# A change to a kernel

A Trainium2 kernel in raw Bass. Each change is traced through the code before it is run; then its result is given, and at the end why.

## The inputs

From the reference program:

~~~python
kernel_name = 'mk_seq_postln_d2_jaxref_r2_342a64'
~~~

The reference program's inputs, by name, type and shape:

~~~text
L0_attn_x: float32 [8, 1024, 512]
L0_attn_Wq: float32 [512, 128]
L0_attn_bq: float32 [128]
L0_attn_Wk: float32 [512, 128]
L0_attn_bk: float32 [128]
L0_attn_Wv: float32 [512, 128]
L0_attn_bv: float32 [128]
L0_attn_Wa: float32 [512, 1]
L0_attn_ba: float32 [1]
L0_attn_Wb: float32 [512, 1]
L0_attn_bb: float32 [1]
L0_attn_Wg: float32 [512, 128]
L0_attn_bg: float32 [128]
L0_attn_Wo: float32 [128, 512]
L0_attn_bo: float32 [512]
L0_ffn_qweights: int32 [6, 512, 512]
L0_ffn_scales: float32 [6, 512, 32]
L0_ffn_biases: float32 [6, 512]
L0_ffn_lora_a: float32 [6, 32, 512]
L0_ffn_lora_b: float32 [6, 512, 32]
L0_ffn_ln_gamma: float32 [3, 512]
L0_ffn_ln_beta: float32 [3, 512]
L1_attn_Wq: float32 [512, 512]
L1_attn_Wkv: float32 [512, 128]
L1_attn_Wk: float32 [128, 512]
L1_attn_Wv: float32 [128, 0]
L1_attn_Wo: float32 [512, 512]
L1_attn_q_g: float32 [32]
L1_attn_k_g: float32 [32]
L1_ffn_U1: float32 [512, 128]
L1_ffn_V1: float32 [128, 2048]
L1_ffn_b1: float32 [2048]
L1_ffn_U2: float32 [2048, 128]
L1_ffn_V2: float32 [128, 512]
L1_ffn_b2: float32 [512]
~~~

## The kernel

This version passes the check below. Parts that the changes do not touch are left out, as marked.

~~~python
import math
from contextlib import ExitStack
import concourse.bass as bass
from concourse import mybir
F32 = mybir.dt.float32
F32R = mybir.dt.float32r
I32 = mybir.dt.int32
U8 = mybir.dt.uint8
ALU = mybir.AluOpType
ACT = mybir.ActivationFunctionType
P = 128
LN_EPS = 1e-5
# ... lines 13 to 22 left out
def as_f32(ap):
    return ap.bitcast(F32)
ASKED = {}
# ... lines 26 to 29 left out
    kept = KeptInSbuf(nc, w, x1.shape)
# ... lines 31 to 33 left out
    x1, w_quantised, x3, kept = ASKED["quantised"]
# ... lines 35 to 37 left out
def size_of(shape, dt=F32):
    return -(-math.prod(shape[1:]) * 4 // 32) * 32
class KeptInSbuf:
    def __init__(self, nc, w, shape):
        batches, _, dim = shape
        self.LAYERS, self.KT, self.R = w["lora_b"].shape[0], dim // P, 512
# ... lines 44 to 47 left out
        self.W_at = [self.base + l * layer for l in range(self.LAYERS)]
        self.W_hi = [placed(nc, f"kept_W_hi{l}", tile, F32R, at) for l, at in enumerate(self.W_at)]
        self.W_lo = [placed(nc, f"kept_W_lo{l}", tile, F32R, at + layer // 2) for l, at in enumerate(self.W_at)]
        self.W_raw = [placed(nc, f"kept_W_raw{l}", tile, F32, self.W_at[l] + layer // 2) for l in range(0, self.LAYERS, 2)]
        at = self.small_at = self.base + self.LAYERS * layer
# ... lines 53 to 60 left out
        self.b_all_at = at
        self.b_all = placed(nc, "kept_b_all", [P, len(self.BIAS_LAYERS), dim], F32, at)
        at += size_of([P, len(self.BIAS_LAYERS), dim])
# ... lines 64 to 69 stand in the diff
    KT = dim // P
    GB = 4
    GROUPS = batches // GB
    CHUNKS = steps // P
    LEVELS = P.bit_length() - 1
    KV = 2 * width + 2
    COLS = KV + 2 * width
# ... lines 77 to 81 left out
    QLAYERS, QKT, RANK = kept.LAYERS, kept.KT, q["lora_b"].shape[2]
    QGROUPS = q["scales"].shape[2]
    QUANT_STEP = 7.5
    STACK = 3 * RANK
    EARLY = 4
    assert QKT == KT == 4 and QLAYERS == 6 and GROUPS == 2 and STACK <= P
    with nc.cleanup_on_exit(), ExitStack() as ctx:
        at_of = {}
        def lay(at, entries, limit=None):
            made = []
            for name, shape, dt in entries:
                at_of[name] = at
                made.append(placed(nc, f"delta_{name}", shape, dt, at))
                at += size_of(shape)
            assert limit is None or at <= limit, (name, at, limit)
            lay.end = at
            return made
        def sem(name):
            return nc.alloc_semaphore(name=f"delta_{name}")
        wide_tile, column = [P, GB, P], [P, GB]
        W_at = kept.W_at + [kept.small_at]
        both, kvab_tile = [P, 2, GB, P], [P, GB, KV]
        gate, khat, kvab, DT, A, qkA, qkT, XZ, S, x_in, x_res = ([None] * GROUPS for _ in range(11))
# ... lines 105 to 108 left out
        qkT[0], XZ[0], S[0], A[0], diag = lay(W_at[1], [
            ("qkT0", both, F32), ("XZ0", four_slots, F32), ("S0", [P, GB, 2, P], F32), ("A0", wide_tile, F32), ("diag", wide_tile, F32)], W_at[2])
# ... lines 111 to 115 left out
        w_lo, xT_hi, xT_lo, A[1], DT[1], UT = lay(W_at[4], [
            ("w_lo", [P, KT, COLS], F32R), ("xT_hi", [P, GB, KT, P], F32R), ("xT_lo", [P, GB, KT, P], F32R), ("A1", wide_tile, F32), ("DT1", wide_tile, F32),
            ("UT", wide_tile, F32)], W_at[6])
# ... lines 119 to 141 stand in the diff
        la_st_late, la_late, lbT_late = lay(at_of["qkT1"], [("la_st_late", half, F32), ("la_late", half, F32R), ("lbT_late", half, F32R)], at_of["qkA1"])
# ... lines 143 to 148 stand in the diff
        p_pj = [bank("p_pj0"), bank("p_pj1")]
        p_small = bank("p_small")
        p_wide = bank("p_wide")
        p_pair = [bank("p_pair0"), bank("p_pair1")]
# ... lines 153 to 189 left out
        s_ = {n: sem(n) for n in names}
        prep_names = """scale_in unit_done small_in b_all_in lb_in la_early_in la_late_in x_first lb_hi_done lb_lo_done la_hi_done la_lo_done lbT_ps lbT_done
            dequant_done rows_used wT_ps w_mean_done W_hi_done W_lo_done""".split()
        w_ = {n: sem(f"weights_{n}") for n in prep_names}
        q_in = [sem(f"weights_q_in{l}") for l in range(QLAYERS)]
# ... lines 195 to 223 left out
        def dequants(*tiles):
            return [("dequant", tile, 0) for tile in tiles]
        def with_more(more):
            order = []
            for piece in ORDER:
                order += [piece] + more.get(piece, [])
            return order
# ... lines 231 to 252 left out
        at = ORDER_LAST.index(("g", 5, 0)) + 1
        ORDER_LAST[at:at] = LATE_GATE
        def tail(text):
            units = ((CHUNKS - 1, 1), (CHUNKS - 1, 0))
            order = []
            for word in text.split():
                what, *i = word.rstrip("'").split(".")
                i = tuple(int(v) for v in i)
                order.append((what, i if len(i) > 1 else i[0] if i else 0, units[word.count("'")]))
# ... lines 262 to 272 stand in the diff
        LATE_BANKS = (p_tr[0], p_tr[1], p_wide, p_pair[0])
        RING_BANK = [EARLY_BANKS[n % 4] if n < EARLY_PIECES else LATE_BANKS[(n - EARLY_PIECES) % 4] for n in range(len(RING))]
        def ring_bank(*piece):
            return RING_BANK[RING.index(piece)]
        def ring_read(eng, bank, pieces):
            for n in reversed(range(pieces)):
                if RING_BANK[n] is bank:
                    what, i = RING[n]
# ... lines 281 to 298 left out
        def run(eng, pieces):
            def preparation(*rounds, order=ORDER):
                for what, i, behind in order:
                    if what in pieces and behind < len(rounds):
                        pieces[what](*rounds[behind], i)
            preparation((0, 0))
            preparation((0, 1), (0, 0))
            with eng.Fori(1, CHUNKS - 1) as c:
                preparation((c, 0), (c - 1, 1), (c - 1, 0))
                preparation((c, 1), (c, 0), (c - 1, 1))
            preparation((CHUNKS - 1, 0), (CHUNKS - 2, 1), (CHUNKS - 2, 0), order=ORDER_PREVIOUS)
            preparation((CHUNKS - 1, 1), (CHUNKS - 1, 0), (CHUNKS - 2, 1), order=ORDER_LAST)
            for what, i, unit in TAIL:
                if what in pieces:
                    pieces[what](*unit, i)
        @block.sync
        def _(sp):
# ... lines 316 to 332 left out
            def load(c, g):
                wait(sp, s_["xT_ps"], GB * (GROUPS * c + g - 1))
                sp.dma_start(x_in[g][:, :, :], rows(x, c, g)).then_inc(x_in_dma[g], 16)
            def load_residual(c, g):
                sp.dma_start(x_res[g][:, :, :], rows(x, c, g)).then_inc(x_res_dma[g], 16)
            with sp.Fori(0, CHUNKS - 2) as c:
                for g in range(GROUPS):
                    load(c + 1, g)
                for g in range(GROUPS):
# ... lines 342 to 348 stand in the diff
            sp.wait_ge(s_["w_hi_done"], 2)
            sp.wait_ge(s_["w_lo_done"], 2)
# ... lines 351 to 353 left out
            sp.wait_ge(s_["xT_ps"], GB * (GROUPS * CHUNKS - 1))
# ... lines 355 to 362 left out
            sp.wait_ge(s_["g_ps"], GROUPS * CHUNKS)
# ... lines 364 to 366 left out
            sp.wait_ge(s_["inverse_ps"], 2 * GROUPS * CHUNKS)
            for i, l in enumerate(kept.BIAS_LAYERS):
                sp.dma_start(kept.b_all[:, i, :], q["biases"][l:l + 1, :].to_broadcast([P, dim])).then_inc(w_["b_all_in"], 16)
            sp.wait_ge(s_["PT_ps"], GROUPS * CHUNKS)
# ... lines 371 to 388 stand in the diff
        def _(pool):
            nc.gpsimd.memset(minus_half[:, :], -0.5).then_inc(s_["filled"], 1)
            nc.gpsimd.memset(eps[:, :], LN_EPS).then_inc(s_["filled"], 1)
            nc.gpsimd.memset(nought[:, :], 0.0).then_inc(s_["filled"], 1)
# ... lines 393 to 432 left out
                nc.gpsimd.tensor_tensor(ogT_lo[:, :, :], og[:, :, :], as_f32(ogT_hi[:, :, :]), ALU.subtract).then_inc(s_["ogT_lo_done"], 1)
# ... lines 434 to 442 left out
                nc.gpsimd.tensor_tensor(shift[:, s:s + 1], minus_mean[:, s:s + 1], rstd[:, s:s + 1], ALU.mult).then_inc(s_["shift_done"], 1)
            def residual(s):
                def piece(c, g, _):
                    if s == 0:
                        pool.wait_ge(x_res_dma[g], 16 * c + 16)
                    nc.gpsimd.tensor_tensor(x_res[g][:, s, :], x_res[g][:, s, :], bo_all[:, :], ALU.add).then_inc(s_["res_done"], 1)
                return piece
            pool.wait_ge(s_["bo_in"], 16)
            def lb_lo(c, g, _):
                pool.wait_ge(w_["lb_hi_done"], 3)
                nc.gpsimd.tensor_tensor(lb3[:, :, 2, :], lb[:, :, :], as_f32(lb3[:, :, 0, :]), ALU.subtract).then_inc(w_["lb_lo_done"], 1)
            def la_lo(c, g, l):
                pool.wait_ge(w_["la_hi_done"], l + 1)
                if l >= 1:
                    pool.wait_ge(w_["lb_lo_done"], 1)
                pool.wait_ge(s_["shift_done"], GB * (GROUPS * CHUNKS - 2) + 1 + l // 2 if l < EARLY else GB * GROUPS * CHUNKS)
                la = of_layer(la_early, la_late, l)[A_LO, :]
                nc.gpsimd.tensor_tensor(la, of_layer(la_st_early, la_st_late, l)[A_LO, :], as_f32(la), ALU.subtract).then_inc(w_["la_lo_done"], 1)
                pool.wait_ge(w_["la_lo_done"], l + 1)
            run(pool, {"KS": residual(0), "U": residual(1), "PT": residual(2), "S": residual(3), "xT": identity, "root": root, "diag": diag_, "part": part, "kA": kA, "qA": qA, "ogT": ogT, "stats": stats_,
                       "lb_lo": lb_lo, "la_lo": la_lo})
        @block.scalar
        def _(act):
            for name, cols in (("Wk", K_OF), ("Wv", V_OF), ("Wq", Q_OF), ("Wg", G_OF)):
                act.dma_start(w_st[:, :, cols], w[name].rearrange("(k p) c -> p k c", p=P)).then_inc(s_["w_in"], 16)
            for j, name in enumerate(("Wa", "Wb")):
                at = AB_OF.start + j
                act.dma_start(w_st[:, :, at:at + 1], w[name].rearrange("(k p) c -> p k c", p=P), allow_slow_non_contiguous=True).then_inc(s_["w_in"], 16)
# ... lines 471 to 556 left out
            def tile(c, g, i):
                l, j = i
                act.wait_ge(w_["wT_ps"], KT * l + j + 1)
                if l % 2 == 0:
                    n = KT * (l // 2) + j
                    nc.scalar.activation(kept.W_raw[l // 2][:, j, :], ring_bank("tile", i)[:, :], ACT.Copy, scale=-1.0 / dim,
                                         accum_out=w_mean[:, n:n + 1]).then_inc(w_["w_mean_done"], 1)
                    act.wait_ge(w_["w_mean_done"], n + 1)
                    nc.scalar.activation(kept.W_hi[l][:, j, :], ring_bank("tile", i)[:, :], ACT.Identity, bias=w_mean[:, n:n + 1]).then_inc(w_["W_hi_done"], 1)
                else:
                    nc.scalar.activation(kept.W_hi[l][:, j, :], ring_bank("tile", i)[:, :], ACT.Copy).then_inc(w_["W_hi_done"], 1)
# ... lines 568 to 570 left out
        def _(dve):
# ... lines 572 to 675 left out
            def stats_(c, g, s):
                n = GROUPS * c + g
                dve.wait_ge(z_done[s], n + 1)
                nc.vector.bn_stats(stats[:, s, :], z[:, s, :]).then_inc(s_["stats_done"], 1)
                wait_apart(dve, s_["stats_done"], GB * n + s + 1, settled)
                nc.vector.bn_aggr(mv[:, s, :], stats[:, s, :]).then_inc(s_["mv_done"], 1)
            def unit_(c, g, _):
                dve.wait_ge(w_["scale_in"], 16)
                nc.vector.tensor_scalar(scale[:, :, :, :], scale[:, :, :, :], 1.0 / QUANT_STEP, None, ALU.mult).then_inc(w_["unit_done"], 1)
                dve.wait_ge(w_["unit_done"], 1)
# ... lines 686 to 692 stand in the diff
                l, j = i
                dve.wait_ge(w_["W_hi_done"], KT * l + j + 1)
                if l % 2 == 0:
                    n = KT * (l // 2) + j
                    nc.vector.scalar_tensor_tensor(kept.W_lo[l][:, j, :], ring_bank("tile", i)[:, :], w_mean[:, n:n + 1], as_f32(kept.W_hi[l][:, j, :]),
                                                   ALU.add, ALU.subtract).then_inc(w_["W_lo_done"], 1)
                else:
                    nc.vector.tensor_tensor(kept.W_lo[l][:, j, :], ring_bank("tile", i)[:, :], as_f32(kept.W_hi[l][:, j, :]), ALU.subtract).then_inc(w_["W_lo_done"], 1)
# ... lines 701 to 703 left out
        def _(pe):
            pe.wait_ge(s_["consts_in"], 16)
            pe.wait_ge(s_["filled"], FILLED)
            mm = nc.tensor.matmul
            for i in range(2):
                mm(p_pj[i][:, :], ident, ident4[:, :, :].rearrange("p s n -> p (s n)"), start=True, stop=True).then_inc(s_["bank_written"], 1)
            def xT(c, g, s):
# ... lines 711 to 904 left out
            def lbT_(c, g, l):
# ... lines 906 to 909 left out
                    last = nc.tensor.transpose(ring_bank("lbT", l)[0:STACK, k * P:(k + 1) * P], as_f32(lb3[:, KT * l + k, :, :]).rearrange("p c r -> p (c r)"), ident)
                last.then_inc(w_["lbT_ps"], 1)
            def tile(c, g, i):
                l, j = i
                if j == 0:
                    pe.wait_ge(w_["dequant_done"], KT * l + KT)
# ... lines 916 to 922 stand in the diff
                    pe.wait_ge(w_["la_lo_done"], l + 1)
# ... lines 924 to 936 stand in the diff
    LAYERS = kept.LAYERS
    BLOCKS = LAYERS // 2
    R = kept.R
    RT = R // P
    STREAMS = 2
    STEPS = chunk_steps // P
    assert dim == 512 and RT == KT == 4 and STREAMS * RT == batches and BLOCKS == 3
    with nc.cleanup_on_exit(), ExitStack() as ctx:
        at = [kept.free_at]
        def sb(name, shape, dt=F32):
            made = placed(nc, f"quant_{name}", shape, dt, at[0])
            at[0] += size_of(shape)
            return made
        def sem(name):
            return nc.alloc_semaphore(name=f"quant_{name}")
        banks = [ctx.enter_context(nc.psum_tensor(f"quant_bank{i}", [P, 512], F32)) for i in range(8)]
        W_hi, W_lo, x_in, b_all, b_col, gamma, beta = kept.W_hi, kept.W_lo, kept.x_in, kept.b_all, kept.b_col, kept.gamma, kept.beta
        ident = kept.ident4[:, 0, :]
        def per_stream(name, shape, dt=F32):
            return [sb(f"{name}{m}", shape, dt) for m in range(STREAMS)]
        x_in_dma = [sem(f"x_in_dma_{m}") for m in range(STREAMS)]
        y_in_dma = [sem(f"y_in_dma_{m}") for m in range(STREAMS)]
# ... lines 959 to 970 stand in the diff
        var = per_stream("var", [P, RT])
        rstd = per_stream("rstd", [P, RT])
        up_var = per_stream("up_var", [P, RT])
        up_rstd = per_stream("up_rstd", [P, RT])
        minus_half = sb("minus_half", [P, RT])
        rstd_row = sb("rstd_row", [P, R])
        b_mean = sb("b_mean", [P, BLOCKS])
        b_mid = sb("b_mid", [P, BLOCKS, KT])
        b_root = sb("b_root", [P, BLOCKS, KT])
        names = """x_out xT_ps h_part h_hi_done h_lo_done h_biased lin_ps sq_done part_done sum_done sum_ps up_var_done up_rstd_done spread_ps row_done normed
# ... lines 981 to 990 stand in the diff
        KS = range(KT)
        FIRST_KS, LAST_K = range(KT - 1), range(KT - 1, KT)
        def several(what, m, b, parts, behind=0):
            return [(what, m, b, i, behind) for i in parts]
        def one(what, m, b, behind=0):
# ... lines 996 to 998 left out
        def pe_between(what, m, b, behind, norm, entering=()):
# ... lines 1000 to 1002 left out
        def pe_order():
            order = pe_between("leave", 0, LAST, 1, (1, LAST, 1), several("enter", 0, 0, KS)) + pe_up(0, 0)
# ... lines 1005 to 1011 left out
        def act_down(m, b, n, a):
            order = several("square", n, a, (3,)) + several("high", m, b, (0,)) + one("spread", n, a) + several("high", m, b, (1,)) + several("gelu", n, a, (0, 1))
# ... lines 1014 to 1016 left out
        def act_order():
            order = act_leave(0, 1, LAST, 1) + act_up(0, 0) + act_leave(1, 0, 0, 0) + act_up(1, 0)
            for b in range(LAST):
                order += act_down(0, b, 1, b) + act_up(0, b + 1) + act_down(1, b, 0, b + 1) + act_up(1, b + 1)
            return order
        def dve_leave(m, n, a, late):
            order = one("total", n, a, late) + one("spread", n, a, late) + several("leave", m, LAST, (0,), 1) + several("normed", n, a, KS, late)
            order += several("leave", m, LAST, (1,), 1) + several("enter", m, 0, (0, 1, 2)) + several("leave", m, LAST, (2,), 1) + several("enter", m, 0, (3,))
            return order + several("low", n, a, KS, late) + several("leave", m, LAST, (3,), 1)
        def dve_down(m, b, n, a):
            order = one("total", n, a) + one("spread", n, a)
# ... lines 1028 to 1031 left out
        def dve_order():
            order = dve_leave(0, 1, LAST, 1) + several("part", 0, 0, (1, 2)) + dve_leave(1, 0, 0, 0) + several("part", 1, 0, (1, 2))
            for b in range(LAST):
                order += dve_down(0, b, 1, b) + several("part", 0, b + 1, (1, 2)) + dve_down(1, b, 0, b + 1) + several("part", 1, b + 1, (1, 2))
            return order
        def pool_order():
            order = one("spread", 1, LAST, 1) + several("leave", 0, LAST, range(RT), 1) + one("spread", 0, 0) + several("leave", 1, LAST, range(RT), 1)
# ... lines 1039 to 1047 stand in the diff
                for what, m, b, i, behind in order:
                    if what in stages:
                        stages[what](t - behind, m, b, i)
            for what, m, b, i, behind in order:
                if behind and what in stages and (what, m) != ("leave", 1):
                    stages[what](STEPS - 1, m, b, i)
            for word in closing.split():
                what, _, i = word.partition(".")
                i = int(i or 0)
                if what == "leave":
# ... lines 1058 to 1063 stand in the diff
        assert len(PRODUCTS) % len(lin) == 0
        lin_of = {piece[:4]: lin[n % len(lin)] for n, piece in enumerate(PRODUCTS)}
        def lin_free(eng, t, *piece):
            n = [p[:4] for p in PRODUCTS].index(piece) - len(lin)
            what, m, b, i, behind = PRODUCTS[n]
            t = t + PRODUCTS[n + len(lin)][4] - behind - (n < 0)
            signal, count = {"down": ("h_part", KT * ((BLOCKS - 1) * t + b) + i + 1), "leave": ("z_done", RT * t + i + 1)}[what]
            wait(eng, S[m][signal], count)
        last_leaves = [shared] + [lin_of["leave", 1, LAST, r] for r in range(1, RT)]
# ... lines 1073 to 1079 stand in the diff
            return x_in[m][:, k, :]
        def ahead(t, m):
            return isinstance(t, int) and (t, m) == (0, 1)
# ... lines 1083 to 1115 left out
        def _(pool):
# ... lines 1117 to 1119 left out
            def spread(t, m, b, _):
# ... lines 1121 to 1123 left out
                nc.gpsimd.tensor_tensor(up_rstd[m][:, :], up_var[m][:, :], minus_half[:, :], ALU.pow).then_inc(s["up_rstd_done"], 1)
            def leave(t, m, b, r):
                s = S[m]
                n = RT * t + r + 1
                c = slice(r, r + 1)
                wait_apart(pool, s["mv_done"], n, (filled, 1))
# ... lines 1130 to 1142 stand in the diff
                act.wait_ge(b_done, 2 * BLOCKS)
                nc.scalar.activation(b_root[:, :, :], b_mid[:, :, :], ACT.Copy, scale=ROOT).then_inc(b_done, 1)
                act.wait_ge(b_done, 2 * BLOCKS + 1)
            def enter(t, m, b, k):
                s = S[m]
                act.wait_ge(s["xT_ps"], KT * t + k + 1)
                nc.scalar.activation(h_hi[m][:, k, :], enters_in(t, m)[k][:, :], ACT.Copy).then_inc(s["h_hi_done"], 1)
                if isinstance(t, int) and (t, m, k) == (0, 1, KT - 1):
                    centred_biases()
            def square(t, m, b, j):
# ... lines 1153 to 1155 left out
            def spread(t, m, b, _):
# ... lines 1157 to 1160 left out
            def gelu(t, m, b, k):
# ... lines 1162 to 1164 left out
                nc.scalar.activation(y[m][:, k, :], y[m][:, k, :], ACT.Gelu, bias=beta[:, b, k:k + 1], scale=gamma[:, b, k:k + 1]).then_inc(s["gelu_done"], 1)
            def high(t, m, b, k):
# ... lines 1167 to 1170 left out
                    act.wait_ge(s["h_part"], KT * ((BLOCKS - 1) * t + b) + k + 1)
                nc.scalar.activation(h_hi[m][:, k, :], h(m, k), ACT.Copy).then_inc(s["h_hi_done"], 1)
            def biased(t, m, b, k):
# ... lines 1174 to 1182 stand in the diff
            dve.wait_ge(filled, 1)
            def split_h(t, m, at, k, src):
                s = S[m]
                dve.wait_ge(s["h_hi_done"], KT * (BLOCKS * t + at) + k + 1)
                nc.vector.tensor_tensor(h_lo[m][:, k, :], src, as_f32(h_hi[m][:, k, :]), ALU.subtract).then_inc(s["h_lo_done"], 1)
            def enter(t, m, b, k):
# ... lines 1189 to 1191 left out
            def part(t, m, b, j):
# ... lines 1193 to 1197 left out
            def total(t, m, b, _):
# ... lines 1199 to 1203 left out
            def spread(t, m, b, _):
# ... lines 1205 to 1215 left out
                nc.vector.scalar_tensor_tensor(y[m][:, j, :], tr[j][:, :], b_mid[:, b, j:j + 1], rstd_row[:, :], ALU.add, ALU.mult).then_inc(s["normed"], 1)
# ... lines 1217 to 1225 left out
                nc.vector.scalar_tensor_tensor(h(m, k), lin_of["down", m, b, k][:, :], b_col[:, 2 * b + 1, k:k + 1], old, ALU.add, ALU.add).then_inc(s["h_part"], 1)
# ... lines 1227 to 1229 left out
            def split(t, m, b, k):
# ... lines 1231 to 1237 left out
            def leave(t, m, b, r):
# ... lines 1239 to 1242 left out
                nc.vector.tensor_tensor(y[m][:, r, :], lin_of["leave", m, b, r][:, :], y[m][:, r, :], ALU.add).then_inc(s["z_done"], 1)
                dve.wait_ge(s["z_done"], RT * t + r + 1)
                row_stats(t, m, r, y[m][:, r, :])
                for e in ([r - 1] if r else []) + ([r] if r == RT - 1 else []):
                    n = RT * t + e + 1
                    dve.wait_ge(s["mv_done"], n)
# ... lines 1249 to 1257 stand in the diff
            mm = nc.tensor.matmul
            def parts_of(i):
# ... lines 1260 to 1262 left out
            def enter(t, m, b, k):
# ... lines 1264 to 1273 left out
            def up(t, m, b, i):
# ... lines 1275 to 1289 left out
            def total(t, m, b, _):
# ... lines 1291 to 1297 left out
            def spread(t, m, b, _):
# ... lines 1299 to 1303 left out
            def down(t, m, b, i):
                s = S[m]
                j, ks = parts_of(i)
                out = lin_of["down", m, b, j][:, :]
                cols = slice(j * P, (j + 1) * P)
# ... lines 1309 to 1315 stand in the diff
                    mm(out, W_hi[2 * b + 1][:, k, cols], g_hi[m][:, k, :], start=k == 0, stop=False)
                    mm(out, W_lo[2 * b + 1][:, k, cols], g_hi[m][:, k, :], start=False, stop=False)
# ... lines 1318 to 1320 left out
            def leave(t, m, b, i):
# ... lines 1322 to 1331 left out
                for k in ks:
                    if r == 0:
                        pe.wait_ge(s["g_lo_done"], KT * (BLOCKS * t + b) + k + 1)
                    mm(out, g_hi[m][:, k, span], W_hi[2 * b + 1][:, k, :], start=False, stop=False, skip_group_check=True)
                    mm(out, g_hi[m][:, k, span], W_lo[2 * b + 1][:, k, :], start=False, stop=False, skip_group_check=True)
# ... lines 1337 to 1345 stand in the diff
    KT = dim // P
    HIDDEN = w["V1"].shape[1]
    FT = HIDDEN // P
    R = kept.R
    RT = R // P
    STEPS = batches * chunk_steps // R
    LAG = 3
    RING = LAG + 1
# ... lines 1354 to 1359 left out
    def sem(name):
        return sem_of(f"mlp_{name}")
    def lay(at, entries, limit):
        made = []
        for name, shape, dt in entries:
            made.append(placed(nc, f"mlp_{name}", shape, dt, at))
            at += size_of(shape)
        assert at <= limit, (name, at, limit)
        return made
    shapes = {"U1": [P, KT, P], "V1": [P, HIDDEN], "U2": [P, FT, P], "V2": [P, dim]}
    tile = [P, RT, dim]
    W_at = kept.W_at
    w_st, w_hi, w_lo = {}, {}, {}
# ... lines 1373 to 1376 left out
    w_lo["U2"], w_hi["U1"], w_lo["U1"], w_hi["V2"], w_lo["V2"] = lay(W_at[3], [
        ("U2_lo", shapes["U2"], F32R), ("U1_hi", shapes["U1"], F32R), ("U1_lo", shapes["U1"], F32R), ("V2_hi", shapes["V2"], F32R),
        ("V2_lo", shapes["V2"], F32R)], W_at[4])
# ... lines 1380 to 1393 stand in the diff
    names = """w_hi_done U1_lo V1_lo U2_lo V2_lo b1_in b2_in res_done filled xT_ps xT_hi_done xT_lo_done p_ps p_hi_done p_lo_done
        h_ps gelu_done g_lo_done g_used q_hi_done q_lo_done z_ps z_done stats_done mv_done
        veps_done rstd_done x_done""".split()
    s_ = {n: sem(n) for n in names}
    x_in_dma, x_res_dma, x_out = [[sem(f"{n}{i}") for i in range(2)] for n in ("x_in_dma", "x_res_dma", "x_out")]
    w_in = {n: sem(f"{n}_in") for n in shapes}
# ... lines 1400 to 1582 left out
        mm = nc.tensor.matmul
# ... lines 1584 to 1627 left out
                    sem, before = dead["lin"]
# ... lines 1629 to 1670 left out
def kernel(**inputs):
# ... lines 1672 to 1680 left out
    x1 = nc.dram_tensor("x1_d", shape, F32, kind="Internal").ap()
    x3 = nc.dram_tensor("x3_d", shape, F32, kind="Internal").ap()
# ... lines 1683 to 1690 left out
~~~

## The check

Each version is built for the chip and then run in the instruction-level simulator with its race detector on. The run must end, and the outputs must be finite and agree with the reference within bounds. A version can fail by a data race, a semaphore race, a deadlock, NaN or inf, wrong values, a read of memory that it has not written, or a refusal by the build. The simulator fills memory that was never written with NaN and refuses most reads of bytes that still belong to an earlier tile.

## Change 1, to the kernel above

~~~diff
--- before.py
+++ after.py
@@ -64,6 +64,9 @@
         self.x_in_at = at
         self.x_in = [placed(nc, f"kept_x_in{m}", tile, F32, at + m * size_of(tile)) for m in range(2)]
         self.free_at = at + 2 * size_of(tile)
+    def take_preparation(self, at_of, rows_of, scale, w_mean, factors_of, step, groups):
+        self.rows_of, self.scale, self.w_mean, self.factors_of, self.QUANT_STEP, self.QGROUPS = rows_of, scale, w_mean, factors_of, step, groups
+        self.rows_at, self.spare_at, self.late_factors_at, self.worked_at = at_of["x_in1"], at_of["la_st_late"], at_of["la_late"], at_of["qkA1"]
 def delta_rule_and_weights(nc, x, w, consts, masks, x1, q, kept):
     batches, steps, dim = x.shape
     width = w["Wq"].shape[1]
@@ -119,23 +122,25 @@
         mask, wo_st, sq = lay(kept.b_all_at, [("mask", [P, LEVELS, P], I32), ("wo_st", [P, dim], F32), ("sq", [P, P], F32)], kept.x_in_at)
         gate[1], khat[1], kvab[1], PT, S[1] = lay(kept.x_in_at, [
             ("gate1", wide_tile, F32), ("khat1", wide_tile, F32), ("kvab1", kvab_tile, F32), ("PT", wide_tile, F32), ("S1", [P, GB, 2, P], F32)], kept.free_at)
-        (w_st, x_in[0], x_in[1], w_hi, qkT[1], XZ[1], bR, wU, qkA[1], og, ogT_hi, ogT_lo, z, x_res[0], x_res[1], wo_hi, wo_lo,
-         scale, ss, ss_floor, rn, ab, stats, mv, veps, rstd, minus_half, eps, b_qg, minus_mean, shift, nought, w_mean) = lay(kept.free_at, [
-            ("w_st", [P, KT, COLS], F32), ("x_in0", [P, GB, dim], F32), ("x_in1", [P, GB, dim], F32), ("w_hi", [P, KT, COLS], F32R),
+        (x_in[1], x_in[0], w_st, w_hi, scale, w_mean, qkT[1], XZ[1], bR, wU, qkA[1], og, ogT_hi, ogT_lo, z, x_res[0], x_res[1], wo_hi, wo_lo,
+         ss, ss_floor, rn, ab, stats, mv, veps, rstd, minus_half, eps, b_qg, minus_mean, shift, nought) = lay(kept.free_at, [
+            ("x_in1", [P, GB, dim], F32), ("x_in0", [P, GB, dim], F32), ("w_st", [P, KT, COLS], F32), ("w_hi", [P, KT, COLS], F32R),
+            ("scale", [P, QLAYERS, KT, QGROUPS], F32), ("w_mean", [P, QLAYERS // 2 * KT], F32),
             ("qkT1", both, F32), ("XZ1", four_slots, F32), ("bR", wide_tile, F32), ("wU", wide_tile, F32), ("qkA1", both, F32),
             ("og", wide_tile, F32), ("ogT_hi", wide_tile, F32R), ("ogT_lo", wide_tile, F32R),
             ("z", [P, GB, dim], F32), ("x_res0", [P, GB, dim], F32), ("x_res1", [P, GB, dim], F32), ("wo_hi", [P, dim], F32R), ("wo_lo", [P, dim], F32R),
-            ("scale", [P, QLAYERS, KT, QGROUPS], F32),
             ("ss", column, F32), ("ss_floor", column, F32), ("rn", column, F32), ("ab", [P, GB, 2], F32),
             ("stats", [P, GB, 6], F32), ("mv", [P, GB, 2], F32), ("veps", column, F32), ("rstd", column, F32),
-            ("minus_half", column, F32), ("eps", column, F32), ("b_qg", [P, 2], F32), ("minus_mean", column, F32), ("shift", column, F32), ("nought", column, F32), ("w_mean", [P, QLAYERS // 2 * KT], F32)], nc.sbuf_usable_end)
+            ("minus_half", column, F32), ("eps", column, F32), ("b_qg", [P, 2], F32), ("minus_mean", column, F32), ("shift", column, F32), ("nought", column, F32)], nc.sbuf_usable_end)
         mask_f32, = lay(at_of["z"], [("mask_f32", [P, LEVELS, P], F32)], at_of["x_res0"])
         ident4 = kept.ident4
         ident = ident4[:, 0, :]
         level_L, = lay(at_of["wo_st"], [("level_L", [P, PAIRS, P], F32)], at_of["sq"])
         L += [level_L] * (LEVELS - 2)
         rows_of = lay(at_of["w_st"], [("rows0", [P, KT, dim], F32)]) + lay(at_of["x_in0"], [("rows1", [P, KT, dim], F32)])
+        rows0 = rows_of[0]
         rows_of += lay(at_of["x_in1"], [("rows2", [P, KT, dim], F32)]) + lay(at_of["w_hi"], [("rows3", [P, KT, dim], F32)])
+        rows_of += lay(W_at[5] + size_of([P, KT, dim]), [("rows4", [P, KT, dim], F32)], W_at[6]) + [rows0]
         half = [STACK, EARLY, dim]
         la_early, lbT_early, la_st_early = lay(at_of["w_lo"], [("la_early", half, F32R), ("lbT_early", half, F32R), ("la_st_early", half, F32)], at_of["A1"])
         half = [STACK, QLAYERS - EARLY, dim]
@@ -143,6 +148,7 @@
         def of_layer(early, late, l):
             return early[:, l, :] if l < EARLY else late[:, l - EARLY, :]
         A_LO = slice(RANK, 2 * RANK)
+        kept.take_preparation(at_of, rows_of, scale, w_mean, lambda l: (of_layer(la_early, la_late, l), of_layer(lbT_early, lbT_late, l)), QUANT_STEP, QGROUPS)
         def bank(name):
             return ctx.enter_context(nc.psum_tensor(f"delta_{name}", [P, 512], F32))
         p_tr = [bank("p_tr0"), bank("p_tr1")]
@@ -262,11 +268,9 @@
             return order
         TAIL = tail("""
             stats.2' lbT.0 stats.3' lbT.1 U wU tile.0.0 norm.2' norm.3' lbT.2 PT low.0.0 tile.0.1 S new_S.0 new_S.1 low.0.1 tile.0.2 O low.0.2 tile.0.3 lbT.3 low.0.3
-            ogT dequant.3.1 tile.1.0 low.1.0 attn.0 tile.1.1 attn.1 z.0 stats.0 low.1.1 tile.1.2 z.1 attn.2 low.1.2 stats.1 norm.0 tile.1.3 attn.3 z.2 low.1.3
-            tile.2.0 stats.2 norm.1 z.3 low.2.0 tile.2.1 stats.3 norm.2 low.2.1 tile.2.2 la_hi.4 la_lo.4 dequant.3.2 norm.3 low.2.2 tile.2.3 la_hi.5 la_lo.5
-            dequant.3.3 lbT.4 low.2.3 tile.3.0 dequant.4.0 lbT.5 low.3.0 tile.3.1 dequant.4.1 low.3.1 tile.3.2 dequant.4.2 low.3.2 tile.3.3 dequant.4.3 low.3.3
-            tile.4.0 dequant.5.0 low.4.0 tile.4.1 dequant.5.1 low.4.1 tile.4.2 dequant.5.2 low.4.2 tile.4.3 dequant.5.3 low.4.3
-            tile.5.0 low.5.0 tile.5.1 low.5.1 tile.5.2 low.5.2 tile.5.3 low.5.3 whole_banks""")
+            ogT dequant.3.1 la_hi.4 la_lo.4 la_hi.5 la_lo.5 tile.1.0 lbT.4 low.1.0 lbT.5 dequant.3.2 attn.0 tile.1.1 attn.1 z.0 stats.0 low.1.1 tile.1.2 z.1 attn.2 low.1.2
+            stats.1 norm.0 tile.1.3 attn.3 z.2 low.1.3 stats.2 norm.1 z.3 tile.2.0 stats.3 norm.2 low.2.0 tile.2.1 norm.3 dequant.3.3 low.2.1
+            tile.2.2 low.2.2 tile.2.3 low.2.3""")
         RING = [piece[:2] for piece in TAIL if piece[0] in ("lbT", "tile")]
         EARLY_PIECES = len([piece for piece in TAIL[:TAIL.index(("ogT", 0, (CHUNKS - 1, 1)))] if piece[0] in ("lbT", "tile")])
         EARLY_BANKS = (p_tr[0], p_tr[1], p_pj[0], p_pj[1])
@@ -342,7 +346,7 @@
                     store(c, g)
                     load_residual(c + 1, g)
             def load_rows(l):
-                sp.dma_start(rows_of[l % 4][:, :, :].bitcast(I32), q["qweights"][l].rearrange("(k p) d -> p k d", p=P)).then_inc(q_in[l], 16)
+                sp.dma_start(rows_of[l][:, :, :].bitcast(I32), q["qweights"][l].rearrange("(k p) d -> p k d", p=P)).then_inc(q_in[l], 16)
             def load_la(st, layers, arrived):
                 for i in range(3):
                     sp.dma_start(st[i * RANK:(i + 1) * RANK, :, :], q["lora_a"][layers].rearrange("l r d -> r l d")).then_inc(w_[arrived], 16)
@@ -371,18 +375,19 @@
             sp.wait_ge(s_["qA_done"], GROUPS * CHUNKS)
             load_la(la_st_late, slice(EARLY, QLAYERS), "la_late_in")
             sp.wait_ge(w_["rows_used"], 1)
-            load_rows(4)
+            load_rows(5)
             sp.wait_ge(s_["og_done"], GROUPS * CHUNKS)
             for s in range(GB):
                 sp.wait_ge(x1_out[s], 16 * GROUPS)
             for g in range(GROUPS):
                 sp.dma_start(kept.x_in[g][:, :, :], rows(x1, 0, g)).then_inc(w_["x_first"], 16)
-            sp.wait_ge(w_["rows_used"], 2)
-            load_rows(5)
+            load_rows(4)
             store(CHUNKS - 1, 1)
             sp.wait_ge(w_["small_in"], 48)
             sp.wait_ge(w_["b_all_in"], 48)
             sp.wait_ge(w_["x_first"], 32)
+            for l in (4, 5):
+                sp.wait_ge(q_in[l], 16)
             for s in range(GB):
                 sp.wait_ge(x1_out[s], 16 * GROUPS * CHUNKS)
         @block.gpsimd
@@ -686,7 +691,7 @@
             def dequant(c, g, i):
                 l, k = i
                 dve.wait_ge(q_in[l], 16)
-                tile = rows_of[l % 4][:, k, :].rearrange("p (g n) -> p g n", g=QGROUPS)
+                tile = rows_of[l][:, k, :].rearrange("p (g n) -> p g n", g=QGROUPS)
                 nc.vector.scalar_tensor_tensor(tile, tile.bitcast(I32), QUANT_STEP, scale[:, l, k, :].unsqueeze(2).to_broadcast([P, QGROUPS, dim // QGROUPS]),
                                                ALU.subtract, ALU.mult).then_inc(w_["dequant_done"], 1)
             def low(c, g, i):
@@ -916,7 +921,7 @@
                 ring_free(pe, "tile", i)
                 out = ring_bank("tile", i)
                 for k in range(KT):
-                    last = mm(out[:, k * P:(k + 1) * P], rows_of[l % 4][:, k, j * P:(j + 1) * P], ident, start=k == 0, stop=False, is_transpose=True, skip_group_check=True)
+                    last = mm(out[:, k * P:(k + 1) * P], rows_of[l][:, k, j * P:(j + 1) * P], ident, start=k == 0, stop=False, is_transpose=True, skip_group_check=True)
                 if j == KT - 1:
                     last.then_inc(w_["rows_used"], 1)
                 if j == 0:
@@ -924,13 +929,8 @@
                     pe.wait_ge(w_["lbT_done"], l + 1)
                 mm(out[:, :], of_layer(la_early, la_late, l)[:, j * P:(j + 1) * P], of_layer(lbT_early, lbT_late, l), start=False, stop=True,
                    skip_group_check=True).then_inc(w_["wT_ps"], 1)
-            def whole_banks(c, g, _):
-                pe.wait_ge(s_["UT_done"], GROUPS * c + g + 1)
-                pe.wait_ge(s_["ogT_lo_done"], GROUPS * c + g + 1)
-                for out in (p_small, p_pair[1]):
-                    mm(out[:, :], la_late[:, 0, 0:P], lbT_late[:, 0, :], start=True, stop=True)
             run(pe, {"xT": xT, "kv": kv, "q": q_, "g": g_, "decay": decay, "kT": kT, "kk": kk, "M": M, "Y": Y, "T": T, "X": X, "inverse": inverse,
-                     "KS": KS, "U": U, "wU": wU_, "ST": ST, "PT": PT_, "S": S_, "O": O, "attn": attn, "lbT": lbT_, "tile": tile, "whole_banks": whole_banks})
+                     "KS": KS, "U": U, "wU": wU_, "ST": ST, "PT": PT_, "S": S_, "O": O, "attn": attn, "lbT": lbT_, "tile": tile})
 def quantised_and_low_rank_steps(nc, x1, w, x3, w_last, out, kept):
     batches, chunk_steps, dim = x1.shape
     KT = dim // P
@@ -959,12 +959,18 @@
         x3, out = [dram.rearrange("(b t) d -> b t d", b=batches) for dram in (x3, out)]
         def rows(dram, t, m):
             return dram[m * RT:(m + 1) * RT, bass.ds(t * P, P), :].rearrange("b p d -> p b d")
+        g_at = at[0] = kept.rows_at
+        g_hi, g_lo = zip(*[(sb(f"g_hi{m}", [P, KT, R], F32R), sb(f"g_lo{m}", [P, KT, R], F32R)) for m in range(STREAMS)])
+        at[0] = kept.late_factors_at
+        y1, = [sb("y1", [P, RT, dim])]
+        assert at[0] == kept.worked_at
         h_at = at[0]
         h_hi, h_lo = zip(*[(sb(f"h_hi{m}", [P, KT, R], F32R), sb(f"h_lo{m}", [P, KT, R], F32R)) for m in range(STREAMS)])
         x_next = [placed(nc, f"quant_x_next{m}", [P, RT, dim], F32, h_at + (2 * m + 1) * size_of([P, KT, R])) for m in range(STREAMS)]
-        y = per_stream("y", [P, RT, dim])
-        g_at = at[0]
-        g_hi, g_lo = zip(*[(sb(f"g_hi{m}", [P, KT, R], F32R), sb(f"g_lo{m}", [P, KT, R], F32R)) for m in range(STREAMS)])
+        h_end = at[0]
+        y = [sb("y0", [P, RT, dim]), y1]
+        assert at[0] <= nc.sbuf_usable_end
+        at[0] = kept.spare_at
         sq = [placed(nc, f"quant_sq{m}", [P, KT, R], F32, g_at + (2 * m + 1) * size_of([P, KT, R])) for m in range(STREAMS)]
         stats = per_stream("stats", [P, RT, 6])
         mv = per_stream("mv", [P, RT, 2])
@@ -981,10 +987,15 @@
             stats_done mv_done var_done rstd_done gelu_done g_lo_done mlp_ps h_new z_ps z_done x3_done""".split()
         S = [{n: sem(f"{n}_{m}") for n in names} for m in range(STREAMS)]
         filled, b_done = sem("filled"), sem("b_done")
+        w_ = {n: sem(f"weights_{n}") for n in ("shift_done", "dequant_done", "wT_ps", "w_mean_done", "W_hi_done", "W_lo_done")}
         tr = banks[0:4]
         lin = banks[4:7]
         shared = banks[7]
         first_banks = lin + [shared]
+        TILES = [(l, j) for l in range(3, LAYERS) for j in range(KT)]
+        DEQUANTS = [(l, k) for l in range(4, LAYERS) for k in range(KT)]
+        def tile_bank(i):
+            return lin[TILES.index(i) % len(lin)][:, :]
         by_rows = shared[:, :].rearrange("p (r n) -> p r n", r=RT)
         ROOT = 1.0 / math.sqrt(dim)
         LAST = BLOCKS - 1
@@ -1039,9 +1050,9 @@
             for b in range(LAST):
                 order += one("spread", 1, b) + one("spread", 0, b + 1)
             return order
-        def run(eng, stages, order, closing):
+        def run(eng, stages, order, closing, more):
             first_enters = several("enter", 0, 0, KS) + several("enter", 1, 0, KS)
-            for what, m, b, i, behind in first_enters + [piece for piece in order if piece not in first_enters]:
+            for what, m, b, i, behind in with_more(first_enters + [piece for piece in order if piece not in first_enters], more):
                 if not behind and what in stages:
                     stages[what](0, m, b, i)
             with eng.Fori(1, STEPS) as t:
@@ -1058,6 +1069,25 @@
                     stages[what](STEPS - 1, 1, LAST, i)
                 else:
                     stages[what](i)
+        def tiles(*numbers):
+            return [("tile", 0, 0, TILES[n], 0) for n in numbers]
+        def dequants(*numbers):
+            return [("dequant", 0, 0, DEQUANTS[n], 0) for n in numbers]
+        def with_more(order, more):
+            made = []
+            for piece in order:
+                made += [piece] + more.get(piece[:4], [])
+            return made
+        MORE_PE = {("up", 0, 0, (0, 0)): tiles(0), ("up", 0, 0, (1, 0)): tiles(1), ("up", 0, 0, (1, 1)): tiles(2), ("up", 0, 0, 2): tiles(3), ("up", 0, 0, 3): tiles(4),
+                   ("total", 0, 0, 0): tiles(5), ("spread", 0, 0, 0): tiles(6, 7), ("up", 1, 0, (1, 0)): tiles(8), ("up", 1, 0, (1, 1)): tiles(9), ("up", 1, 0, 2): tiles(10),
+                   ("up", 1, 0, 3): tiles(11)}
+        MORE_ACT = {("enter", 1, 0, KT - 1): tiles(0, 1), ("square", 0, 0, 1): tiles(2), ("square", 0, 0, 2): tiles(3), ("square", 0, 0, 3): tiles(4, 5),
+                    ("spread", 0, 0, 0): tiles(6), ("gelu", 0, 0, 0): tiles(7), ("gelu", 0, 0, 3): tiles(8), ("square", 1, 0, 1): tiles(9), ("square", 1, 0, 2): tiles(10),
+                    ("square", 1, 0, 3): tiles(11)}
+        MORE_DVE = {("enter", 1, 0, KT - 1): tiles(0, 1), ("part", 0, 0, 1): tiles(2), ("part", 0, 0, 2): tiles(3), ("total", 0, 0, 0): tiles(4), ("spread", 0, 0, 0): tiles(5),
+                    ("normed", 0, 0, KT - 1): tiles(6), ("low", 0, 0, 0): tiles(7), ("low", 0, 0, KT - 1): tiles(8), ("part", 1, 0, 1): tiles(9), ("part", 1, 0, 2): tiles(10),
+                    ("total", 1, 0, 0): tiles(11)}
+        MORE_POOL = {("spread", 0, 0, 0): dequants(5, 6, 7)}
         ORDER_PE = pe_order()
         PRODUCTS = [("leave", m, LAST, r, 1) for m in range(STREAMS) for r in range(RT)]
         PRODUCTS += [("down", m, b, j, 0) for b in range(LAST) for m in range(STREAMS) for j in KS]
@@ -1073,7 +1103,7 @@
         dead = {"W0": (S[1]["lin_ps"], KT * (BLOCKS * (STEPS - 1) + 1)), "W1": (S[1]["mlp_ps"], KT * ((BLOCKS - 1) * (STEPS - 1) + 1)),
                 "W4": (S[1]["lin_ps"], KT * BLOCKS * STEPS), "h0": (S[0]["z_ps"], RT * STEPS), "h1": (S[1]["z_ps"], RT * STEPS),
                 "tr": (S[1]["g_lo_done"], KT * (BLOCKS * STEPS - 1)), "lin": (S[1]["z_done"], RT * (STEPS - 1))}
-        at_of = {"h0": kept.x_in_at, "h1": kept.x_in_at + size_of([P, RT, dim]), "hi_lo0": h_at, "g_hi_lo0": g_at, "free": at[0]}
+        at_of = {"h0": kept.x_in_at, "h1": kept.x_in_at + size_of([P, RT, dim]), "hi_lo0": h_at, "h_end": h_end, "g_hi_lo0": g_at, "g_end": g_at + 2 * STREAMS * size_of([P, KT, R]), "free": at[0], "free_end": kept.late_factors_at}
         mlp = low_rank_mlp(nc, sem, x3, w_last, out, kept, rows, tr, last_leaves, dead, at_of)
         block = ctx.enter_context(nc.Block())
         def h(m, k):
@@ -1130,13 +1160,23 @@
                 nc.gpsimd.tensor_scalar(var[m][:, c], mv[m][:, r, 1:2], 1.0 + LN_EPS, LN_EPS * LN_EPS, ALU.mult, ALU.add).then_inc(s["var_done"], 1)
                 pool.wait_ge(s["var_done"], n)
                 nc.gpsimd.tensor_tensor(rstd[m][:, c], var[m][:, c], minus_half[:, c], ALU.pow).then_inc(s["rstd_done"], 1)
-            run(pool, {"spread": spread, "leave": leave}, pool_order(), "leave.0 leave.1 leave.2 leave.3")
+            def dequant(t, m, b, i):
+                l, k = i
+                n = KT * (l - 4) + k + 1
+                tile = kept.rows_of[l][:, k, :].rearrange("p (g n) -> p g n", g=kept.QGROUPS)
+                nc.gpsimd.tensor_scalar(tile, tile.bitcast(I32), kept.QUANT_STEP, None, ALU.subtract).then_inc(w_["shift_done"], 1)
+                pool.wait_ge(w_["shift_done"], n)
+                nc.gpsimd.tensor_tensor(tile, tile, kept.scale[:, l, k, :].unsqueeze(2).to_broadcast([P, kept.QGROUPS, dim // kept.QGROUPS]),
+                                        ALU.mult).then_inc(w_["dequant_done"], 1)
+            for n in range(5):
+                dequant(0, 0, 0, DEQUANTS[n])
+            run(pool, {"dequant": dequant, "spread": spread, "leave": leave}, pool_order(), "leave.0 leave.1 leave.2 leave.3", MORE_POOL)
             mlp["gpsimd"](pool)
         @block.scalar
         def _(act):
             def centred_biases():
                 for b in range(BLOCKS):
-                    nc.scalar.activation(y[1][:, b, :], b_all[:, b, :], ACT.Copy, scale=-1.0 / dim, accum_out=b_mean[:, b:b + 1]).then_inc(b_done, 1)
+                    nc.scalar.activation(y[0][:, b, :], b_all[:, b, :], ACT.Copy, scale=-1.0 / dim, accum_out=b_mean[:, b:b + 1]).then_inc(b_done, 1)
                 act.wait_ge(b_done, BLOCKS)
                 for b in range(BLOCKS):
                     nc.scalar.activation(b_mid[:, b, :], b_col[:, 2 * b, :], ACT.Identity, bias=b_mean[:, b:b + 1]).then_inc(b_done, 1)
@@ -1174,9 +1214,20 @@
                 s = S[m]
                 act.wait_ge(s["h_lo_done"], KT * (BLOCKS * t + b) + k + 1)
                 nc.scalar.activation(h(m, k), h(m, k), ACT.Identity, bias=b_col[:, 2 * b + 1, k:k + 1]).then_inc(s["h_biased"], 1)
+            def tile(t, m, b, i):
+                l, j = i
+                n = TILES.index(i) + 1
+                act.wait_ge(w_["wT_ps"], n)
+                if l % 2 == 0:
+                    column = kept.w_mean[:, KT * (l // 2) + j:KT * (l // 2) + j + 1]
+                    nc.scalar.activation(kept.W_raw[l // 2][:, j, :], tile_bank(i), ACT.Copy, scale=-1.0 / dim, accum_out=column).then_inc(w_["w_mean_done"], 1)
+                    act.wait_ge(w_["w_mean_done"], j + 1)
+                    nc.scalar.activation(W_hi[l][:, j, :], tile_bank(i), ACT.Identity, bias=column).then_inc(w_["W_hi_done"], 1)
+                else:
+                    nc.scalar.activation(W_hi[l][:, j, :], tile_bank(i), ACT.Copy).then_inc(w_["W_hi_done"], 1)
             first, steps_of_mlp = mlp["scalar"](act)
-            run(act, {"enter": enter, "square": square, "spread": spread, "gelu": gelu, "high": high, "biased": biased, **first}, act_order(),
-                "U1 V1 U2 xT.0 xT.1 V2 xT.2 xT.3 P")
+            run(act, {"tile": tile, "enter": enter, "square": square, "spread": spread, "gelu": gelu, "high": high, "biased": biased, **first}, act_order(),
+                "U1 V1 U2 xT.0 xT.1 V2 xT.2 xT.3 P", MORE_ACT)
             steps_of_mlp()
         @block.vector
         def _(dve):
@@ -1249,9 +1300,17 @@
                     dve.wait_ge(s["rstd_done"], n)
                     nc.vector.tensor_scalar(y[m][:, e, :], y[m][:, e, :], mv[m][:, e, 0:1], rstd[m][:, e:e + 1],
                                             ALU.subtract, ALU.mult).then_inc(s["x3_done"], 1)
+            def tile(t, m, b, i):
+                l, j = i
+                dve.wait_ge(w_["W_hi_done"], TILES.index(i) + 1)
+                if l % 2 == 0:
+                    column = kept.w_mean[:, KT * (l // 2) + j:KT * (l // 2) + j + 1]
+                    nc.vector.scalar_tensor_tensor(W_lo[l][:, j, :], tile_bank(i), column, as_f32(W_hi[l][:, j, :]), ALU.add, ALU.subtract).then_inc(w_["W_lo_done"], 1)
+                else:
+                    nc.vector.tensor_tensor(W_lo[l][:, j, :], tile_bank(i), as_f32(W_hi[l][:, j, :]), ALU.subtract).then_inc(w_["W_lo_done"], 1)
             first, steps_of_mlp = mlp["vector"](dve)
-            run(dve, {"enter": enter, "part": part, "total": total, "spread": spread, "normed": normed, "low": low, "down": down, "split": split, "leave": leave, **first}, dve_order(),
-                "leave.0 xT.0 xT.1 U1 leave.1 xT.2 xT.3 leave.2 V1.0 U2.0 P leave.3")
+            run(dve, {"tile": tile, "enter": enter, "part": part, "total": total, "spread": spread, "normed": normed, "low": low, "down": down, "split": split, "leave": leave, **first}, dve_order(),
+                "leave.0 xT.0 xT.1 U1 leave.1 xT.2 xT.3 leave.2 V1.0 U2.0 P leave.3", MORE_DVE)
             steps_of_mlp()
         @block.tensor
         def _(pe):
@@ -1309,7 +1368,7 @@
                 if 0 in ks:
                     lin_free(pe, t, "down", m, b, j)
                     if isinstance(t, int) and (t, m, b) == (0, 0, 0):
-                        pe.wait_ge(S[1]["h_lo_done"], KT)
+                        pe.wait_ge(w_["W_lo_done"], len(TILES))
                 for k in ks:
                     if j == 0:
                         pe.wait_ge(s["g_lo_done"], KT * (BLOCKS * t + b) + k + 1)
@@ -1337,9 +1396,23 @@
                     last = mm(out, g_lo[m][:, k, span], W_hi[2 * b + 1][:, k, :], start=False, stop=k == KT - 1, skip_group_check=True)
                 if KT - 1 in ks:
                     last.then_inc(s["z_ps"], 1)
+            def tile(t, m, b, i):
+                l, j = i
+                n = TILES.index(i)
+                if n == 0:
+                    pe.wait_ge(S[1]["h_lo_done"], KT)
+                if n >= len(lin):
+                    pe.wait_ge(w_["W_lo_done"], n - len(lin) + 1)
+                if l >= 4 and j == 0:
+                    pe.wait_ge(w_["dequant_done"], KT * (l - 3))
+                out = tile_bank(i)
+                for k in KS:
+                    mm(out[:, k * P:(k + 1) * P], kept.rows_of[l][:, k, j * P:(j + 1) * P], ident, start=k == 0, stop=False, is_transpose=True, skip_group_check=True)
+                la, lbT = kept.factors_of(l)
+                mm(out, la[:, j * P:(j + 1) * P], lbT, start=False, stop=True, skip_group_check=True).then_inc(w_["wT_ps"], 1)
             first, steps_of_mlp = mlp["tensor"](pe)
-            run(pe, {"enter": enter, "up": up, "total": total, "spread": spread, "down": down, "leave": leave, **first}, ORDER_PE,
-                "leave.0 xT.0 xT.1 leave.1 xT.2 xT.3 leave.2 P leave.3")
+            run(pe, {"tile": tile, "enter": enter, "up": up, "total": total, "spread": spread, "down": down, "leave": leave, **first}, ORDER_PE,
+                "leave.0 xT.0 xT.1 leave.1 xT.2 xT.3 leave.2 P leave.3", MORE_PE)
             steps_of_mlp()
 def low_rank_mlp(nc, sem_of, x3, w, out, kept, rows, tr, last_leaves, dead, at_of):
     batches, chunk_steps, dim = x3.shape
@@ -1380,14 +1453,14 @@
     x_in = lay(W_at[4], [("x_in0", tile, F32), ("x_in1", tile, F32)], W_at[5])
     x_res = [lay(at_of[f"h{i}"], [(f"x_res{i}", tile, F32)], kept.free_at)[0] for i in range(2)]
     xT_hi, xT_lo, g_hi, g_lo = lay(at_of["hi_lo0"], [
-        ("xT_hi", [P, KT, R], F32R), ("xT_lo", [P, KT, R], F32R), ("g_hi", [P, RING, R], F32R), ("g_lo", [P, RING, R], F32R)], at_of["g_hi_lo0"])
+        ("xT_hi", [P, KT, R], F32R), ("xT_lo", [P, KT, R], F32R), ("g_hi", [P, RING, R], F32R), ("g_lo", [P, RING, R], F32R)], at_of["h_end"])
     p_hi0, p_hi1, p_lo0, p_lo1, q_hi, q_lo = lay(at_of["g_hi_lo0"], [
-        (name, [P, R], F32R) for name in ("p_hi0", "p_hi1", "p_lo0", "p_lo1", "q_hi", "q_lo")], at_of["free"])
+        (name, [P, R], F32R) for name in ("p_hi0", "p_hi1", "p_lo0", "p_lo1", "q_hi", "q_lo")], at_of["g_end"])
     p_hi, p_lo = [p_hi0, p_hi1], [p_lo0, p_lo1]
-    z = lay(at_of["g_hi_lo0"] + 2 * size_of(tile), [("z0", tile, F32), ("z1", tile, F32)], at_of["free"])
+    z = lay(at_of["g_hi_lo0"] + 2 * size_of(tile), [("z0", tile, F32), ("z1", tile, F32)], at_of["g_end"])
     eps, minus_half, stats, mv, veps, rstd = lay(at_of["free"], [
         ("eps", [P, RT], F32), ("minus_half", [P, RT], F32), ("stats", [P, RT, 6], F32), ("mv", [P, RT, 2], F32), ("veps", [P, RT], F32),
-        ("rstd", [P, RT], F32)], nc.sbuf_usable_end)
+        ("rstd", [P, RT], F32)], at_of["free_end"])
     ident = kept.ident4[:, 0, :]
     p_io, p_q, p_h = tr[0:2], tr[2:4], last_leaves
     p_p = p_io[0]
~~~

### Trace

1. Hunks in order.
 - `take_preparation` stores delta tiles and addresses on `kept`.
 - The delta layout is reordered: x_in1, x_in0, w_st, w_hi, scale, w_mean come first. `rows4` is new at `W_at[5] + 8192`, and `rows_of[5]` is rows0.
 - `kept.take_preparation(...)` is called.
 - TAIL is rewritten. `la_hi.4 la_lo.4 la_hi.5 la_lo.5` move ahead of `tile.1.0`, `lbT.4`/`lbT.5` move up, and tiles 3 to 5, dequants 4 to 5 and `whole_banks` go.
 - `load_rows`, `dequant` and `tile` index `rows_of[l]`. On SP, rows 5 load after `rows_used` 1, rows 4 load later, and `q_in[4]` and `q_in[5]` are awaited at the end.
 - `whole_banks` is removed; it wrote p_small and p_pair1.
 - The second function gets a new layout of g, y, h and small tiles, new `weights_*` semaphores, TILES on banks 4 to 6, MORE_* tables, and new pieces: dequant on Pool and tile on PE, ACT and DVE.
 - `centred_biases` uses `y[0]`, and the first `down` waits for `W_lo_done` 12.
 - The MLP limits are changed.

2. Layout of the first function. `dim` is 512 and the group width is 128, so a [P,4,512] tile is 8192 bytes and a layer is 16384. `rows4` fills offsets 24576 to 32768 from `W_at[4]`, ending exactly at the limit `W_at[6]`. With COLS 514, w_lo is 8224 bytes, so A1 starts at 24608. The early factors, three of 8192, end at 24576, so they do not touch rows4.

3. Does the rows 4 load overwrite live A1, DT1 or UT? SP waits `og_done` for `GROUPS * CHUNKS` and x1_out before it. The last unit's O and S stand before `ogT` in TAIL on PE, and og needs O's result, so the uses visible here are over. The lines defining those users are left out.

4. Does `load_rows(5)` into rows0 come too early? It waits `rows_used` 1, incremented by the last transpose of tile 0.3, the final reader of rows0. That closes it.

5. Assertion `at[0] == kept.worked_at`: `la_late` starts at qkT1 + 4096, and y1 adds 8192, giving qkT1 + 12288. qkA1 starts at qkT1 + 4096 + XZ1 + 2048 + 2048. Equality needs XZ to be 4096 bytes. The `W_at[1]` layout bounds it: qkT0 4096 + XZ0 + S0 4096 + A0 2048 + diag 2048 must fit 16384, so XZ is at most 4096. The `la_st_late` layout, 12288 bytes ending by qkA1, needs XZ of at least 4096. Thus it is exactly 4096 and the assertion holds.

6. Space after `spare_at`: 4096 bytes lie before `late_factors_at`. rstd_row takes 2048; stats, mv and columns take a few hundred more. This fits. The total up to `sbuf_usable_end` cannot be formed from the printed lines.

7. TAIL on Pool, run by hand. `run` executes the pieces in TAIL order on each engine's queue. Pool has "ogT", "stats" and "la_lo" among its pieces. Its sequence in the new TAIL is stats.2', stats.3', the residual and other pieces, ogT, la_lo.4, la_lo.5, stats.0, stats.1, stats.2, stats.3.

8. What does la_lo.4 wait for? The unchanged lines read `pool.wait_ge(s_["shift_done"], GB * (GROUPS * CHUNKS - 2) + 1 + l // 2 if l < EARLY else GB * GROUPS * CHUNKS)`. For l = 4, EARLY = 4, so the conditional takes the else branch: 4 * 2 * CHUNKS = 8 * CHUNKS.

9. Who increments `shift_done`? The printed line is `nc.gpsimd.tensor_tensor(shift[:, s:s + 1], minus_mean[:, s:s + 1], rstd[:, s:s + 1], ALU.mult).then_inc(s_["shift_done"], 1)`, on Pool, one per s. It uses minus_mean and rstd, which need the unit's mean and variance, so it belongs to the Pool "stats" piece. There are GB = 4 per unit and 2 * CHUNKS units, so 8 * CHUNKS is the full count over the kernel, including the last unit.

10. Count at la_lo.4. After stats.3' of unit (CHUNKS - 1, 0) the units finished are 2 * CHUNKS - 1, so shift_done is 8 * CHUNKS - 4. The four missing increments come from stats.0 to stats.3 of unit (CHUNKS - 1, 1), which now stand behind la_lo.4 on the same Pool queue. In the old TAIL, stats.3 stood before la_hi.4 and la_lo.4, so the wait could be met.

11. Could another engine supply the increments? Even if the shift line sat in some other Pool piece, it would depend on DVE bn_aggr of the last unit's z. z.0 follows `attn.0`, and attn.0 follows `lbT.4` and tile.1.0 in TAIL. No increment from the last unit can precede la_lo.4 on Pool. The full Trainium overview says each engine has its own instruction stream, so Pool's blocked wait is not bypassed by Pool's later instructions.

12. Consequences. Pool stops at la_lo.4. DVE can still reach its own stats pieces, but the Pool stats pieces that produce shift never issue. SP's final waits on x1_out for all units also stay unmet. Since la_lo waits itself before any increment, no race in timing can release it.

13. Removed `whole_banks`: it held waits on UT_done and ogT_lo_done and whole-bank writes to p_small and p_pair1. The next function's first writers of those banks are left out; the new `tile` begins each bank with `start=k == 0`, which clears the bank's written bits, after which its other blocks overwrite (the Trainium skill, PSUM page). The added tile accesses raise no fault in that respect.

14. Second function, briefly. Tile n waits `W_lo_done` n - 2 before reusing one of three banks, and W_lo follows W_hi on the same tile, so both readers are past. DVE writes W_lo[5], the bytes of rows4, only after tile 5.0, behind every layer-4 transpose on PE. W_hi[4] and W_raw[2] overwrite the early factors only after tile 4.0, behind layer 3. Pool's dequants 0 to 4 precede its run, and rows 4 and 5 were awaited by SP before the first function ended. Nothing there fails earlier than the Pool stop.

15. Weighing: the self-wait on Pool in the first function is met on every schedule and comes before anything in the second function. The forecast is that the run hangs with Pool at `shift_done` 8 * CHUNKS while the count stays at 8 * CHUNKS - 4.

Verdict before the run: it deadlocks (chance of passing: 3 in 100).

### Result

The version deadlocked.

~~~text
DeadlockException: Deadlock detected!
simulate(): machine quiescent with 30 timeline(s) still parked — deadlock:
  core 0 I-1690: parked on SemWait { wait: SyncWait { sync_type: semaphore, id: 173, ant_name: Some("delta_shift_done"), wait_mode: sem_ge_imm, wait_value: Some(61), wait_reg: None }, receive_overhead_ns: 8 }
  core 0 I-2709: parked on SemWait { wait: SyncWait { sync_type: semaphore, id: 193, ant_name: Some("delta_weights_W_hi_done"), wait_mode: sem_ge_imm, wait_value: Some(8), wait_reg: None }, receive_overhead_ns: 7 }
[cut]
~~~

## Trying a fix

Steps 8 to 10 found it. With `CHUNKS` 8, Pool's wait for 64 is likely in the cut lines; the printed 61 and `W_hi_done` 8 fit `norm.0` and `low.1.3`, starved behind it. `la_lo` must instead settle its new predecessor, `ogT`, whose count reaches 16.

~~~diff
--- before.py
+++ after.py
@@ -461,5 +461,8 @@
                 if l >= 1:
                     pool.wait_ge(w_["lb_lo_done"], 1)
-                pool.wait_ge(s_["shift_done"], GB * (GROUPS * CHUNKS - 2) + 1 + l // 2 if l < EARLY else GB * GROUPS * CHUNKS)
+                if l < EARLY:
+                    pool.wait_ge(s_["shift_done"], GB * (GROUPS * CHUNKS - 2) + 1 + l // 2)
+                else:
+                    pool.wait_ge(s_["ogT_lo_done"], GROUPS * CHUNKS)
                 la = of_layer(la_early, la_late, l)[A_LO, :]
                 nc.gpsimd.tensor_tensor(la, of_layer(la_st_early, la_st_late, l)[A_LO, :], as_f32(la), ALU.subtract).then_inc(w_["la_lo_done"], 1)
~~~

The last `ogT` stands before `la_lo.4` on Pool, so 16 is reachable, and waiting for it also settles the earlier Pool work as the old wait did. `la_lo` still waits for itself, which covers the later `stats`. The risk is a second fault the hang hid: a similar count in the left-out `la_hi`, the altered bank ring, or the second function's reused bytes and `sbuf_usable_end`. The printed lines favour a pass. Chance of passing: 80 in 100.

The patched version passed the check.

The run confirms that the last `ogT` count is reachable at `la_lo.4` and that no hidden fault stops the patched version in the simulator; it was not run on a chip. The patch cures the hang and keeps the whole change. The try wrongly counted `sbuf_usable_end` among the faults that the hang could hide: the layout asserts hold when the kernel is built, and the failing version was built and simulated. That the old wait was there to settle earlier Pool work, and that `ogT_lo_done` ends the `ogT` piece, rest on left-out lines. By the printed `TAIL`, `la_lo.4` and `la_lo.5` could instead be moved back behind the last unit's `stats.3`, which would make the old wait reachable again; that was not run.

## Why change 1 failed

The rule comes from the code: a wait cannot be met by increments issued only later on its own queue. The old TAIL put `stats.3` of the last unit before `la_lo.4`, which protected the earlier kernel. The Trainium skill's overview gives each engine its own instruction stream, so a chip would hang too (not run).

The trace in hindsight. The forecast was right, by the true cause. Steps 8 to 10 decided it. Two clauses elsewhere do not hold, and the verdict rests on neither.

Step 12 lets DVE reach its own stats pieces, but `stats.2` and `stats.3` of the last unit stand behind `low.1.3` in the new TAIL, where DVE likely parks, so it reaches only `stats.0` and `stats.1`. Step 11 takes the order of pieces in TAIL as an order between engines: no printed line makes `tile.1.0`, `attn.0` or `z.0` wait for `la_lo.4`, so a shift made on another engine could have come first. What decides is that the shift line stands on Pool.

Step 9 placed that line in the "stats" piece though its surrounding lines are left out; the parked wait for 61 supports it. Step 3 rested on left-out users of A1 and DT1, and step 6 left the total space unformed. That the failing version was built already settles that the space fits, and the patched version's pass settles that the checker accepts the rows 4 load. Step 14's claims on the second function were untested by the failing run, but the patched version shares those lines and ran through. The trace named no second fault.

To carry over. When pieces are moved in a shared per-engine order, recount every wait inside a moved piece against the increments that the same engine has issued by the new place, above all waits whose count means "all units".
